# A change to a kernel

A Trainium2 kernel in Tile for eight cores. Each change is traced through the code before it is run; then its result is given, and at the end why.

## The inputs

From the reference program:

~~~python
kernel_name = 'mk_adj_ffn_d1_adj_r2_56a2d4'
~~~

The reference program's inputs, by name, type and shape, before any split over the cores:

~~~text
x: bfloat16 [8, 1024, 128]
adj: bfloat16 [8, 1024, 1024]
nodemask: bfloat16 [8, 1024]
L0_gnn_weight: bfloat16 [5, 128, 128]
L0_gnn_w_ih: bfloat16 [384, 128]
L0_gnn_w_hh: bfloat16 [384, 128]
L0_gnn_b_ih: bfloat16 [384]
L0_gnn_b_hh: bfloat16 [384]
L0_ffn_Wr: bfloat16 [128, 8]
L0_ffn_br: bfloat16 [8]
L0_ffn_W1: bfloat16 [8, 128, 256]
L0_ffn_b1: bfloat16 [8, 256]
L0_ffn_W2: bfloat16 [8, 256, 128]
L0_ffn_b2: bfloat16 [8, 128]
L0_ffn_gamma: bfloat16 [128]
L0_ffn_beta: bfloat16 [128]
~~~

## The kernel

This version passes the check below. Lines that stand in the diff are not repeated here, as marked.

~~~python
import math
from concourse import bass, mybir
from concourse.kernels.custom_comms.operand import get_peer_info
from concourse.libnrt import PhysicalAddress, logical_to_physical_core_id
from concourse.masks import make_identity
ACT = mybir.ActivationFunctionType
ALU = mybir.AluOpType
AX = mybir.AxisListType
ENG = mybir.EngineType
BF = mybir.dt.bfloat16
F32 = mybir.dt.float32
U32 = mybir.dt.uint32
P = 128
N = 1024
NB = 8
NC = 4
CW = 256
E = 8
L = 5
CORES = [list(range(8))]
LN_EPS = 1e-5
EXP_LN_SET = "natural_log_exp_and_others"
def input_shard_spec():
    shard = ("core_a", "core_b", "hbm")
    return {
        "x": (shard, None, None),
        "adj": (shard, None, None),
        "nodemask": (shard, None),
    }
def chip_core(arm, rank):
    logical = arm.logical - arm.logical % 8 + rank
    return PhysicalAddress.from_phys(logical_to_physical_core_id(logical, arm.node_id_4), node_id=arm.node_id_4)
def send(nc, cc, arm, c, every, mine, out_v):
    rank = arm.logical % 8
    if rank:
        to = get_peer_info(arm.pa, chip_core(arm, 0))
        cc.remote_dma(
            every[:, rank, :], mine, remote_sem=cc.sems[c],
            pid=to.peer_pid, routing_id=to.peer_routing_id, dma_engine_mask=to.peer_dma_mask,
        )
        return
    cc.wait_entry_barrier(synchronizes=[every[:]])
    nc.sync.dma_start(out_v[c][:, 0], mine)
    inc = sum(bin(get_peer_info(chip_core(arm, r), arm.pa).peer_dma_mask).count("1") for r in range(1, 8))
    cc.wait_inc(cc.sems[c], inc, acquire=[every[:]])
    nc.sync.dma_start(out_v[c][:, 1:], every[:, 1:])
def kernel(tc, ins, outs):
    nc = tc.nc
    out = outs[0]
    mm = nc.tensor.matmul
    V = nc.vector
    S = nc.scalar
    G = nc.gpsimd
    with (
        tc.sbuf_pool(name="const", bufs=1) as const,
        tc.sbuf_pool(name="work", bufs=2) as work,
        tc.psum_pool(name="psum", bufs=1) as psum,
    ):
        def ps(tag, shape, dt=F32):
            return psum.tile(shape, dt, name="ps" + tag, tag=tag, bufs=2)
        S.preload_act_table_set(EXP_LN_SET)
        load = nc.sync.dma_start
        xs = [const.tile([P, 4, P], BF, name=f"xs{u}") for u in range(2)]
        for u in range(2):
            load(xs[u][:], ins["x"][0].rearrange("(b p) d -> p b d", p=P)[:, 4 * u : 4 * u + 4, :])
        pieces = [(0, 2), (2, 4), (4, 6), (6, 7), (7, 8)]
        adj = [const.tile([P, hi - lo, N], BF, name=f"adj{lo}") for lo, hi in pieces]
        amat = [const.tile([P, hi - lo, N], BF, name=f"amat{lo}") for lo, hi in pieces]
        block = {b: amat[i][:, b - lo, :] for i, (lo, hi) in enumerate(pieces) for b in range(lo, hi)}
        adj_src = ins["adj"][0].rearrange("(b p) j -> p b j", p=P)
        def load_adj(i):
            lo, hi = pieces[i]
            load(adj[i][:], adj_src[:, lo:hi, :])
        wg = [const.tile([P, P], BF, name=f"wg{l}") for l in range(L)]
        wih = const.tile([P, 3, P], BF, name="wih")
        whh = const.tile([P, 3, P], BF, name="whh")
        bias_rows = const.tile([6, P], BF, name="bias_rows")
        load_adj(0)
        load(whh[:], ins["L0_gnn_w_hh"].rearrange("(g c) d -> c g d", c=P))
        load(wih[:], ins["L0_gnn_w_ih"].rearrange("(g c) d -> c g d", c=P))
        load(wg[0][:], ins["L0_gnn_weight"][0])
        load_adj(1)
        load(bias_rows[0:3, :], ins["L0_gnn_b_ih"].rearrange("(g c) -> g c", c=P))
        load(bias_rows[3:6, :], ins["L0_gnn_b_hh"].rearrange("(g c) -> g c", c=P))
        for i in range(2, 5):
            load_adj(i)
        for l in range(1, L):
            load(wg[l][:], ins["L0_gnn_weight"][l])
        rows = const.tile([1, 2 * P + E], BF, name="rows")
        load(rows[:, 0:P], ins["L0_ffn_gamma"][:].unsqueeze(0))
        load(rows[:, P : 2 * P], ins["L0_ffn_beta"][:].unsqueeze(0))
        load(rows[:, 2 * P :], ins["L0_ffn_br"][:].unsqueeze(0))
        wr = const.tile([P, E], BF, name="wr")
# ... lines 94 to 101 stand in the diff
        load(w1[:], ins["L0_ffn_W1"].rearrange("e d f -> d e f"))
        w2 = const.tile([P, E, 2, P], BF, name="w2")
        load(w2[:], ins["L0_ffn_W2"].rearrange("e (g f) d -> f e g d", f=P))
        warm_src = const.tile([P, 512], BF, name="warm_src")
        V.memset(warm_src[:], 0.0)
        ident = const.tile([P, P], BF, name="ident")
        make_identity(nc, ident[:])
        cr = const.tile([P, P + E], BF, name="cr")
        V.tensor_scalar(cr[:, 0:P], ident[:], -1.0 / P, None, op0=ALU.add)
        mean_w = const.tile([P, P], BF, name="mean_w")
        V.memset(mean_w[:], 1.0 / P)
        eps = const.tile([P, 1], F32, name="eps")
        V.memset(eps[:], LN_EPS)
        ones_row = const.tile([1, P], BF, name="ones_row")
        V.memset(ones_row[:], 1.0)
        ones_f = const.tile([P, P], F32, name="ones_f")
# ... lines 118 to 125 stand in the diff
        whhT = const.tile([P, 3, P], BF, name="whhT")
        bias = const.tile([P, 6], F32, name="bias")
        brz = const.tile([P, 2], F32, name="brz")
        b1T = const.tile([P, 2, E], F32, name="b1T")
        gb = const.tile([P, 2 * P], BF, name="gb")
        def warm(n):
            pw = ps("M", [P, 512])
            for i in range(n):
                mm(pw[:], lhsT=warm_src[:, 0:P], rhs=warm_src[:], start=True, stop=True)
        late = []
        def late_weights():
            pb = ps("M", [P, 2, E])
            for g in range(2):
                mm(pb[:, g, :], lhsT=b1r[:, g, :], rhs=ident[0:E, 0:E], start=True, stop=True)
            pc = ps("M", [P, 2 * P + E])
            mm(pc[:, 0 : 2 * P], lhsT=ones_row[:], rhs=rows[:, 0 : 2 * P], start=True, stop=True)
            mm(pc[:, 2 * P :], lhsT=cr[:, 0:P], rhs=wr[:], start=True, stop=True)
            late.extend((pb, pc))
        def late_weights_out():
            pb, pc = late
            V.tensor_copy(b1T[:], pb[:])
            S.copy(gb[:], pc[:, 0 : 2 * P])
            V.tensor_scalar(cr[:, P:], pc[:, 2 * P :], 1.0 / N, None, op0=ALU.mult)
        x1T = [const.tile([P, CW], BF, name=f"x1T{c}") for c in range(NC)]
        hm = [const.tile([P, CW], BF, name=f"hm{c}") for c in range(NC)]
        mcols = [maskT[:, c * CW : (c + 1) * CW] for c in range(NC)]
        def message(l, c, h):
            pm = ps("M", [P, 2, P])
            for k in range(2):
                mm(pm[:, k, :], lhsT=h[c][:, k * P : (k + 1) * P], rhs=wg[l][:], start=True, stop=True)
            ms = work.tile([P, 2, P], BF, name=f"ms{c}")
            return ms, pm
        def message_out(on_dve, ms, pm):
            if on_dve:
                V.tensor_copy(ms[:], pm[:])
            else:
                S.copy(ms[:], pm[:])
        def aggregate(pa, j, c, ms, ks=(0, 1)):
            for k in ks:
                mm(
                    pa[j][:], lhsT=ms[:, k, :], rhs=block[2 * c + k][:, j * 512 : (j + 1) * 512],
                    start=(c == 0 and k == 0), stop=(c == NC - 1 and k == 1),
                )
        def gate_rz(c, h):
            prz = ps("RZ", [P, 2, CW])
            mm(prz[:, 0, :], lhsT=whhT[:, 0, :], rhs=h[c][:], start=True, stop=False, skip_group_check=True)
            mm(prz[:, 1, :], lhsT=whhT[:, 1, :], rhs=h[c][:], start=False, stop=False, skip_group_check=True)
            return prz
        def gate_n(c, h):
            pih = ps("IH", [P, 2, CW])
            mm(pih[:, 1, :], lhsT=whhT[:, 2, :], rhs=h[c][:], start=True, stop=True, skip_group_check=True)
            return pih
        def gate_i(prz, pih, ag):
            mm(prz[:, 0, :], lhsT=wihT[:, 0, :], rhs=ag[:], start=False, stop=False, skip_group_check=True)
            mm(prz[:, 1, :], lhsT=wihT[:, 1, :], rhs=ag[:], start=False, stop=True, skip_group_check=True)
            mm(pih[:, 0, :], lhsT=wihT[:, 2, :], rhs=ag[:], start=False, stop=True, skip_group_check=True)
        def agg_out(pa, c):
# ... lines 183 to 216 stand in the diff
            return v
        def dve3(l, c, v, zh):
# ... lines 219 to 225 stand in the diff
        x1v = [t[:].rearrange("d (p b) -> d b p", b=2) for t in x1T]
        pxn = [None] * NC
        def ln2_center(c):
            pxn[c] = ps("M" if c < 2 else "A", [P, 2, P + E])
            for b in range(2):
                mm(pxn[c][:, b, :], lhsT=x1v[c][:, b, :], rhs=cr[:], start=True, stop=True)
        def ln2_square(c, on_dve):
            if on_dve:
                st = work.tile([P, 2, 6], F32, name="stx")
                for b in range(2):
                    V.bn_stats(st[:, b, :], pxn[c][:, b, 0:P])
                for b in range(2):
                    V.bn_aggr(mvx[:, c, b, :], st[:, b, :])
                return
            for b in range(2):
                junk = work.tile([P, P], BF, name="junk")
                S.activation(
                    junk[:], pxn[c][:, b, 0:P], ACT.Square, scale=P**-0.5, accum_out=mvx[:, c, b, 1:2]
                )
# ... lines 245 to 251 stand in the diff
            V.tensor_scalar(amat[i][:], adj[i][:], 0.0, None, op0=ALU.not_equal)
        warm(5)
        pxc = []
        sq = []
        pvar = []
        rs = []
        def gate_weights(src, dst):
            pt = ps("IH", [P, 3, P], BF)
# ... lines 260 to 312 stand in the diff
        convert(2)
        V.tensor_copy(bias[:], pb[:])
        V.tensor_tensor(brz[:], bias[:, 0:2], bias[:, 3:5], op=ALU.add)
        rz = [None] * NC
        ih = [None] * NC
        for c in range(2):
# ... lines 319 to 325 stand in the diff
        for l in range(L):
# ... lines 327 to 411 stand in the diff
        lnv = work.tile([P, NC * 2], F32, name="lnv")
        S.activation(lnv[:], mvx[:, :, :, 1].rearrange("p c b -> p (c b)"), ACT.Ln, bias=eps[:])
# ... lines 414 to 419 stand in the diff
            rstd[:].rearrange("p c b -> p (c b)").unsqueeze(2).broadcast_to([P, NC * 2, E]), op=ALU.mult,
        )
        part = work.tile([P, E], F32, name="part")
        V.tensor_reduce(part[:], prod[:].rearrange("p s e -> p e s"), axis=AX.X, op=ALU.add)
        pl = ps("RZ", [P, E])
        mm(pl[:], lhsT=ones_row[:], rhs=rows[:, 2 * P :], start=True, stop=False)
        mm(pl[:], lhsT=ones_f[:], rhs=part[:], start=False, stop=True)
# ... lines 427 to 433 stand in the diff
            pn = ps("RZ", [P, 2, CW])
            for i in range(2):
# ... lines 436 to 447 stand in the diff
        sm = work.tile([P, 1], F32, name="sm")
        S.activation(ex[:], pl[:], ACT.Exp, bias=nmx[:], accum_out=sm[:])
        S.preload_act_table(ACT.Gelu)
        ri = work.tile([P, 1], F32, name="ri")
        V.reciprocal(ri[:], sm[:])
        rw = work.tile([P, E], F32, name="rw")
        V.tensor_scalar(rw[:], ex[:], ri[:], None, op0=ALU.mult)
        rwall = work.tile([P, 8, E], F32, name="rwall")
# ... lines 456 to 483 stand in the diff
        tot = work.tile([P, E], F32, name="tot")
        V.tensor_reduce(tot[:], rwall[:].rearrange("p r e -> p e r"), axis=AX.X, op=ALU.add)
        sc = work.tile([P, E], F32, name="sc")
        V.reciprocal(sc[:], tot[:])
        ss = work.tile([P, E], F32, name="ss")
        V.scalar_tensor_tensor(ss[:], sc[:], 1.0 / cap, rwc[:], op0=ALU.min, op1=ALU.mult)
        top = work.tile([P, 8], F32, name="top")
        V.max(top[:], ss[:])
        idx = work.tile([P, 8], U32, name="idx")
# ... lines 493 to 511 stand in the diff
                        p1[:],
                        lhsT=w1[:, bass.ds(e_pe[k], 1), f * P : (f + 1) * P].rearrange("p o f -> p (o f)"),
# ... lines 514 to 623 stand in the diff
~~~

## The check

Each version is built for the chip and then run in the instruction-level simulator with its race detector on. The run must end, and the outputs must be finite and agree with the reference within bounds. A version can fail by a data race, a semaphore race, a deadlock, NaN or inf, wrong values, a read of memory that it has not written, or a refusal by the build. The simulator fills memory that was never written with NaN and refuses most reads of bytes that still belong to an earlier tile. Tile gives a tile its slot at its first write; tiles of one tag take their slots in the order in which the code first writes them, while other ready work may be reordered; a deadlock over slots is found when the kernel is built. The race detector takes semaphore waits and drains, with what follows from them, as order. Queue order serves between TensorE's matmuls and transposes, except in the row-tile case below; on another engine it does not order a compute instruction's write after an earlier compute instruction's read, whatever the distance. It also counts as data races, when nothing orders them, two engines on one PSUM bank and 32-partition quadrant, reads included; two matmuls from different row tiles of one tiling mode into one bank and quadrant; and two Pool instructions in which different Q7 cores both read or both write the same 16 partitions, the cores being counted from each operand's start partition. A wait on an engine's compute instruction covers its earlier compute instructions. Most reads of SBUF or PSUM bytes last written under another tensor's name are refused, padding included.

## Change 1, to the kernel above

~~~diff
--- before.py
+++ after.py
@@ -94,8 +94,8 @@
         load(wr[:], ins["L0_ffn_Wr"][:, :])
         b1r = const.tile([E, 2, P], BF, name="b1r")
         load(b1r[:], ins["L0_ffn_b1"].rearrange("e (g f) -> e g f", f=P))
-        b2r = const.tile([1, E, P], BF, name="b2r")
-        load(b2r[:], ins["L0_ffn_b2"][:, :].unsqueeze(0))
+        b2r = const.tile([E, P], BF, name="b2r")
+        load(b2r[:], ins["L0_ffn_b2"][:, :])
         maskT = const.tile([P, N], BF, name="maskT")
         load(maskT[:], ins["nodemask"][:, :].broadcast_to([P, N]))
         w1 = const.tile([P, E, 2 * P], BF, name="w1")
@@ -118,8 +118,8 @@
         G.memset(ones_f[:], 1.0)
         neghalf = const.tile([P, 2], F32, name="neghalf")
         G.memset(neghalf[:], -0.5)
-        econst = const.tile([P, E], F32, name="econst")
-        G.memset(econst[:], math.e)
+        iota = const.tile([E, 1], F32, name="iota")
+        G.iota(iota[:], pattern=[[0, 1]], base=0, channel_multiplier=1, allow_small_or_imprecise_dtypes=True)
         xT = [const.tile([P, CW], BF, name=f"xT{c}") for c in range(NC)]
         hT = [work.tile([P, CW], BF, name=f"hT{c}") for c in range(NC)]
         wihT = const.tile([P, 3, P], BF, name="wihT")
@@ -183,34 +183,40 @@
             a = work.tile([P, CW], BF, name=f"ag{c}")
             S.copy(a[:], pa[c // 2][:, (c % 2) * CW : (c % 2 + 1) * CW])
             return a
-        def sig(l, c, prz, h):
+        def sig(c, prz):
             r = work.tile([P, CW], BF, name=f"r{c}")
             z = work.tile([P, CW], BF, name=f"z{c}")
             S.activation(r[:], prz[:, 0, :], ACT.Sigmoid, bias=brz[:, 0:1])
             S.activation(z[:], prz[:, 1, :], ACT.Sigmoid, bias=brz[:, 1:2])
+            return r, z
+        def keep(l, c, z, h):
             zh = work.tile([P, CW], BF, name=f"zh{c}")
             G.tensor_tensor(zh[:], z[:], (hm if l == L - 1 else h)[c][:], op=ALU.mult)
-            return r, z, zh
-        def dve1(l, c, r, z, pih):
+            if l == L - 1:
+                zx = work.tile([P, CW], BF, name=f"zx{c}")
+                G.tensor_tensor(zx[:], zh[:], xT[c][:], op=ALU.add)
+                return zx
+            return zh
+        def dve_t(c, pih, r):
             t = work.tile([P, CW], BF, name=f"t{c}")
             V.scalar_tensor_tensor(t[:], pih[:, 1, :], bias[:, 5:6], r[:], op0=ALU.add, op1=ALU.mult)
+            return t
+        def dve_t2(c, pih, t):
+            t2 = work.tile([P, CW], BF, name=f"t2{c}")
+            V.tensor_tensor(t2[:], pih[:, 0, :], t[:], op=ALU.add)
+            return t2
+        def comp(l, c, z):
             zc = work.tile([P, CW], BF, name=f"zc{c}")
             V.tensor_scalar(zc[:], z[:], -1.0, 1.0, op0=ALU.mult, op1=ALU.add)
-            t2 = work.tile([P, CW], BF, name=f"t2{c}")
-            V.tensor_tensor(t2[:], pih[:, 0, :], t[:], op=ALU.add)
             if l == L - 1:
                 zcm = work.tile([P, CW], BF, name=f"zcm{c}")
                 V.tensor_tensor(zcm[:], zc[:], mcols[c], op=ALU.mult)
-                zc = zcm
-            return t2, zc
+                return zcm
+            return zc
         def tanh(c, t2):
             nn = work.tile([P, CW], BF, name=f"nn{c}")
             S.activation(nn[:], t2[:], ACT.Tanh, bias=bias[:, 2:3])
             return nn
-        def residual(c, zh):
-            zx = work.tile([P, CW], BF, name=f"zx{c}")
-            V.tensor_tensor(zx[:], zh[:], xT[c][:], op=ALU.add)
-            return zx
         def dve2(c, zc, nn):
             v = work.tile([P, CW], BF, name=f"v{c}")
             V.tensor_tensor(v[:], zc[:], nn[:], op=ALU.mult)
@@ -219,7 +225,36 @@
             dst = x1T[c] if l == L - 1 else work.tile([P, CW], BF, name=f"hT{c}")
             V.tensor_tensor(dst[:], v[:], zh[:], op=ALU.add)
             return dst
-        xcn = [const.tile([P, 2, P], BF, name=f"xcn{c}") for c in range(NC)]
+        w2c = const.tile([P, E, 2, 2 * P], BF, name="w2c")
+        b2c = const.tile([E, 2 * P], BF, name="b2c")
+        def times_gamma(lo, hi):
+            n = hi - lo
+            V.tensor_tensor(
+                w2c[:, lo:hi, :, P:].rearrange("f e g d -> f (e g) d"),
+                w2c[:, lo:hi, :, 0:P].rearrange("f e g d -> f (e g) d"),
+                gb[:, 0:P].unsqueeze(1).broadcast_to([P, 2 * n, P]), op=ALU.mult,
+            )
+        def experts_centre(l):
+            lo = 2 * l
+            src = w2[:, lo : lo + 2].rearrange("f e g d -> f (e g) d")
+            nm = work.tile([P, 4], F32, name="nm")
+            V.tensor_reduce(nm[:], src, axis=AX.X, op=ALU.add)
+            V.tensor_scalar(nm[:], nm[:], 1.0 / P, None, op0=ALU.mult)
+            V.tensor_tensor(
+                w2c[:, lo : lo + 2, :, 0:P].rearrange("f e g d -> f (e g) d"), src,
+                nm[:].unsqueeze(2).broadcast_to([P, 4, P]), op=ALU.subtract,
+            )
+            if l:
+                times_gamma(lo - 2, lo)
+            if l == 3:
+                times_gamma(lo, lo + 2)
+            if l == 2:
+                nb = work.tile([E, 1], F32, name="nb")
+                V.tensor_reduce(nb[:], b2r[:], axis=AX.X, op=ALU.add)
+                V.tensor_scalar(nb[:], nb[:], -1.0 / P, None, op0=ALU.mult)
+                V.tensor_scalar(b2c[:, 0:P], b2r[:], nb[:], None, op0=ALU.add)
+                V.tensor_tensor(b2c[:, P:], b2c[:, 0:P], gb[0:E, 0:P], op=ALU.mult)
+        xcn = [const.tile([P, 2, 2 * P], BF, name=f"xcn{c}") for c in range(NC)]
         lgt = const.tile([P, NC, 2, E], F32, name="lgt")
         mvx = const.tile([P, NC, 2, 2], F32, name="mvx")
         rstd = const.tile([P, NC, 2], F32, name="rstd")
@@ -245,7 +280,7 @@
         def ln2_logit(c):
             V.tensor_copy(lgt[:, c], pxn[c][:, :, P:])
         def ln2_out(c):
-            S.copy(xcn[c][:], pxn[c][:, :, 0:P])
+            S.copy(xcn[c][:, :, 0:P], pxn[c][:, :, 0:P])
         ordered = tc.manual_schedule(engines={ENG.PE, ENG.Activation, ENG.DVE, ENG.Pool})
         ordered.__enter__()
         def convert(i):
@@ -260,53 +295,62 @@
             for g in range(3):
                 nc.tensor.transpose(pt[:, g, :], src[:, g, :], ident[:])
             V.tensor_copy(dst[:], pt[:])
+        px = []
         for u in range(2):
-            px = ps("IH", [P, 4, P], BF)
+            px.append(ps("IH", [P, 4, P], BF))
             for k in range(4):
-                nc.tensor.transpose(px[:, k, :], xs[u][:, k, :], ident[:])
+                nc.tensor.transpose(px[u][:, k, :], xs[u][:, k, :], ident[:])
+        for u in range(2):
             pc = ps("RZ", [P, 2, CW])
             for i in range(2):
                 c = 2 * u + i
-                V.tensor_copy(xT[c][:], px[:, 2 * i : 2 * i + 2, :].rearrange("p k q -> p (k q)"))
+                V.tensor_copy(xT[c][:], px[u][:, 2 * i : 2 * i + 2, :].rearrange("p k q -> p (k q)"))
                 mm(pc[:, i, :], lhsT=cr[:, 0:P], rhs=xT[c][:], start=True, stop=True)
             pxc.append(pc)
             s = work.tile([P, 2, CW], BF, name="sq")
             S.activation(s[:], pc[:], ACT.Square)
             sq.append(s)
-        convert(0)
-        for u in range(2):
+        lnt = []
+        def x_var(u):
             pv = ps("A", [P, 512])
             mm(pv[:], lhsT=mean_w[:], rhs=sq[u][:].rearrange("p i q -> p (i q)"), start=True, stop=True)
             pvar.append(pv)
-            ln = work.tile([P, 512], F32, name="lnx")
-            S.activation(ln[:], pvar[u][:], ACT.Ln, bias=eps[:])
-            r = work.tile([P, 2, CW], F32, name="rsx")
-            S.activation(r[:].rearrange("p i q -> p (i q)"), ln[:], ACT.Exp, scale=-0.5)
-            rs.append(r)
+        def x_ln(u):
+            lnt.append(work.tile([P, 512], F32, name="lnx"))
+            S.activation(lnt[u][:], pvar[u][:], ACT.Ln, bias=eps[:])
+        def x_exp(u):
+            rs.append(work.tile([P, 2, CW], F32, name="rsx"))
+            S.activation(rs[u][:].rearrange("p i q -> p (i q)"), lnt[u][:], ACT.Exp, scale=-0.5)
+        def normal_x(c):
+            V.tensor_tensor(hT[c][:], pxc[c // 2][:, c % 2, :], rs[c // 2][:, c % 2, :], op=ALU.mult)
+        x_var(0)
+        x_ln(0)
+        x_var(1)
+        convert(0)
+        x_exp(0)
+        x_ln(1)
+        x_exp(1)
         gate_weights(whh, whhT)
         gate_weights(wih, wihT)
         warm(2)
         ms = [None] * NC
         pms = [None] * NC
-        def normal_x(c):
-            V.tensor_tensor(hT[c][:], pxc[c // 2][:, c % 2, :], rs[c // 2][:, c % 2, :], op=ALU.mult)
         normal_x(0)
         normal_x(1)
-        convert(1)
         for c in range(2):
             ms[c], pms[c] = message(0, c, hT)
-            message_out(False, ms[c], pms[c])
+            message_out(True, ms[c], pms[c])
         normal_x(2)
         normal_x(3)
-        warm(1)
+        convert(1)
         pa = [ps("A", [P, 512]) for j in range(2)]
         aggregate(pa, 0, 0, ms[0])
         aggregate(pa, 1, 0, ms[0])
-        aggregate(pa, 0, 1, ms[1])
-        aggregate(pa, 1, 1, ms[1])
         for c in range(2, NC):
             ms[c], pms[c] = message(0, c, hT)
             message_out(False, ms[c], pms[c])
+        aggregate(pa, 0, 1, ms[1])
+        aggregate(pa, 1, 1, ms[1])
         S.preload_act_table(ACT.Sigmoid)
         pb = ps("M", [P, 6])
         mm(pb[:], lhsT=bias_rows[:], rhs=ident[0:6, 0:6], start=True, stop=True)
@@ -319,7 +363,7 @@
             rz[c] = gate_rz(c, hT)
             ih[c] = gate_n(c, hT)
         aggregate(pa, 0, 2, ms[2])
-        aggregate(pa, 1, 2, ms[2])
+        aggregate(pa, 1, 2, ms[2], ks=(0,))
         convert(3)
         convert(4)
         aggregate(pa, 0, 3, ms[3])
@@ -327,85 +371,107 @@
             last = l == L - 1
             ag = [agg_out(pa, 0), agg_out(pa, 1), None, None]
             new = [None] * NC
+            aggregate_tail = lambda: (aggregate(pa, 1, 2, ms[2], ks=(1,)), aggregate(pa, 1, 3, ms[3]))
             gate_i(rz[0], ih[0], ag[0])
             gate_i(rz[1], ih[1], ag[1])
-            aggregate(pa, 1, 3, ms[3])
-            s0 = sig(l, 0, rz[0], hT)
-            t2_0, zc0 = dve1(l, 0, s0[0], s0[1], ih[0])
-            s1 = sig(l, 1, rz[1], hT)
-            if l == 2:
+            aggregate_tail()
+            rz[2] = None
+            r0, z0 = sig(0, rz[0])
+            t0 = dve_t(0, ih[0], r0)
+            t20 = dve_t2(0, ih[0], t0)
+            r1, z1 = sig(1, rz[1])
+            t1 = dve_t(1, ih[1], r1)
+            zh0 = keep(l, 0, z0, hT)
+            zh1 = keep(l, 1, z1, hT)
+            zc0 = comp(l, 0, z0)
+            nn0 = tanh(0, t20)
+            t21 = dve_t2(1, ih[1], t1)
+            zc1 = comp(l, 1, z1)
+            ag[2] = agg_out(pa, 2)
+            ag[3] = agg_out(pa, 3)
+            nn1 = tanh(1, t21)
+            if l == 1:
                 late_weights_out()
             rz[2] = gate_rz(2, hT)
             rz[3] = gate_rz(3, hT)
-            nn0 = tanh(0, t2_0)
-            t2_1, zc1 = dve1(l, 1, s1[0], s1[1], ih[1])
-            ag[2] = agg_out(pa, 2)
-            ag[3] = agg_out(pa, 3)
-            zh0 = residual(0, s0[2]) if last else s0[2]
+            ih[2] = gate_n(2, hT)
+            gate_i(rz[2], ih[2], ag[2])
             v0 = dve2(0, zc0, nn0)
             new[0] = dve3(l, 0, v0, zh0)
-            nn1 = tanh(1, t2_1)
-            ih[2] = gate_n(2, hT)
-            gate_i(rz[2], ih[2], ag[2])
-            ih[3] = gate_n(3, hT)
-            s2 = sig(l, 2, rz[2], hT)
-            zh1 = residual(1, s1[2]) if last else s1[2]
-            v1 = dve2(1, zc1, nn1)
             nms = [None] * NC
             if not last:
-                nms[0], pm = message(l + 1, 0, new)
-                message_out(True, nms[0], pm)
+                nms[0], pm0 = message(l + 1, 0, new)
+            ih[3] = gate_n(3, hT)
             gate_i(rz[3], ih[3], ag[3])
+            v1 = dve2(1, zc1, nn1)
+            if not last:
+                message_out(True, nms[0], pm0)
             new[1] = dve3(l, 1, v1, zh1)
-            if last:
-                ln2_center(0)
-                ln2_center(1)
-            t2_2, zc2 = dve1(l, 2, s2[0], s2[1], ih[2])
-            s3 = sig(l, 3, rz[3], hT)
+            r2, z2 = sig(2, rz[2])
+            r3, z3 = sig(3, rz[3])
+            zh2 = keep(l, 2, z2, hT)
+            zh3 = keep(l, 3, z3, hT)
             if l == L - 2:
                 for c in range(2):
                     G.tensor_tensor(hm[c][:], new[c][:], mcols[c], op=ALU.mult)
             if not last:
+                nrz = [gate_rz(0, new), None, None, None]
+                nih = [None] * NC
+                nms[1], pm1 = message(l + 1, 1, new)
+                message_out(False, nms[1], pm1)
                 npa = [ps("A", [P, 512]) for j in range(2)]
                 aggregate(npa, 0, 0, nms[0])
-                nms[1], pm = message(l + 1, 1, new)
-                message_out(False, nms[1], pm)
                 aggregate(npa, 1, 0, nms[0])
                 aggregate(npa, 0, 1, nms[1])
                 aggregate(npa, 1, 1, nms[1])
-            nn2 = tanh(2, t2_2)
-            t2_3, zc3 = dve1(l, 3, s3[0], s3[1], ih[3])
-            zh2 = residual(2, s2[2]) if last else s2[2]
+            else:
+                ln2_center(0)
+                ln2_center(1)
+                ln2_square(0, False)
+            t2 = dve_t(2, ih[2], r2)
+            t22 = dve_t2(2, ih[2], t2)
+            t3 = dve_t(3, ih[3], r3)
+            zc2 = comp(l, 2, z2)
+            nn2 = tanh(2, t22)
+            t23 = dve_t2(3, ih[3], t3)
+            zc3 = comp(l, 3, z3)
+            nn3 = tanh(3, t23)
+            if not last:
+                nrz[1] = gate_rz(1, new)
+                nih[0] = gate_n(0, new)
             v2 = dve2(2, zc2, nn2)
             new[2] = dve3(l, 2, v2, zh2)
-            if last:
-                ln2_square(0, False)
-            nn3 = tanh(3, t2_3)
-            if not last:
-                nrz = [gate_rz(0, new), None, None, None]
-                nih = [gate_n(0, new), None, None, None]
-                nms[2], pm = message(l + 1, 2, new)
-                message_out(False, nms[2], pm)
-                nrz[1] = gate_rz(1, new)
-                nih[1] = gate_n(1, new)
-            zh3 = residual(3, s3[2]) if last else s3[2]
             v3 = dve2(3, zc3, nn3)
             new[3] = dve3(l, 3, v3, zh3)
             if l == L - 2:
                 for c in range(2, NC):
                     G.tensor_tensor(hm[c][:], new[c][:], mcols[c], op=ALU.mult)
             if not last:
-                nms[3], pm = message(l + 1, 3, new)
-                message_out(False, nms[3], pm)
+                nms[2], pm2 = message(l + 1, 2, new)
+                message_out(False, nms[2], pm2)
+                nih[1] = gate_n(1, new)
+                nms[3], pm3 = message(l + 1, 3, new)
+                message_out(False, nms[3], pm3)
                 aggregate(npa, 0, 2, nms[2])
                 aggregate(npa, 0, 3, nms[3])
-                if l == 1:
+                if l == 0:
                     late_weights()
-                aggregate(npa, 1, 2, nms[2])
+                aggregate(npa, 1, 2, nms[2], ks=(0,))
                 hT, ms, pa, rz, ih = new, nms, npa, nrz, nih
+                experts_centre(l)
         S.preload_act_table_set(EXP_LN_SET)
         ln2_center(2)
         ln2_center(3)
+        x1b = [const.tile([P, 4, P], BF, name=f"x1b{q}") for q in range(2)]
+        px1 = []
+        for q in range(2):
+            px = ps("IH", [P, 4, P], BF)
+            for i in range(2):
+                for b in range(2):
+                    nc.tensor.transpose(px[:, 2 * i + b, :], x1v[2 * q + i][:, b, :], ident[:])
+            px1.append(px)
+        def x1_natural(q):
+            V.tensor_tensor(x1b[q][:], px1[q][:], gb[:, P:].unsqueeze(1).broadcast_to([P, 4, P]), op=ALU.add)
         ln2_square(2, True)
         ln2_square(3, True)
         ln2_square(1, False)
@@ -414,6 +480,7 @@
         S.activation(rstd[:].rearrange("p c b -> p (c b)"), lnv[:], ACT.Exp, scale=-0.5)
         for c in range(NC):
             ln2_logit(c)
+        x1_natural(0)
         prod = work.tile([P, NC * 2, E], F32, name="prod")
         V.tensor_tensor(
             prod[:], lgt[:].rearrange("p c b e -> p (c b) e"),
@@ -427,7 +494,7 @@
         dg = [const.tile([P, 2, P], BF, name=f"dg{c}") for c in range(NC)]
         xn2T = [const.tile([P, 2, CW], BF, name=f"xn2T{q}") for q in range(2)]
         def diagonal(c):
-            eng = V if c < 2 else G
+            eng = G if c == 3 else V
             for b in range(2):
                 eng.tensor_scalar(dg[c][:, b, :], ident[:], rstd[:, c, b : b + 1], None, op0=ALU.mult)
         def normal(q):
@@ -436,12 +503,19 @@
                 for b in range(2):
                     c = 2 * q + i
                     mm(
-                        pn[:, i, b * P : (b + 1) * P], lhsT=xcn[c][:, b, :], rhs=dg[c][:, b, :],
+                        pn[:, i, b * P : (b + 1) * P], lhsT=xcn[c][:, b, 0:P], rhs=dg[c][:, b, :],
                         start=True, stop=True,
                     )
-            return pn
+            S.copy(xn2T[q][:], pn[:])
+        def xcn_gamma(c):
+            V.tensor_tensor(
+                xcn[c][:, :, P:], xcn[c][:, :, 0:P], gb[:, 0:P].unsqueeze(1).broadcast_to([P, 2, P]), op=ALU.mult
+            )
         for c in range(NC):
             ln2_out(c)
+        diagonal(3)
+        x1_natural(1)
+        diagonal(0)
         nmx = work.tile([P, 1], F32, name="nmx")
         V.tensor_reduce(nmx[:], pl[:], axis=AX.X, op=ALU.max, negate=True)
         ex = work.tile([P, E], F32, name="ex")
@@ -456,28 +530,16 @@
         with tc.collective(replica_groups=CORES, shared_outs=[rwall[:]], sems=1) as cc:
             inc = cc.remote_dma_broadcast_einops(rwall[:], rw[:], remote_sem=cc.sems[0], repeat="R p f -> S p R f")
             cc.wait_inc(cc.sems[0], inc, acquire=[rwall[:]])
-        diagonal(0)
-        diagonal(1)
-        warm(2)
-        pn0 = normal(0)
         cap = float(math.ceil(8 * N * 1.25 / E)) / N
         rwc = work.tile([P, E], F32, name="rwc")
+        diagonal(1)
         V.tensor_scalar(rwc[:], rw[:], cap, None, op0=ALU.mult)
-        V.tensor_copy(xn2T[0][:], pn0[:])
         diagonal(2)
-        diagonal(3)
-        pn1 = normal(1)
-        x1b = [const.tile([P, 4, P], BF, name=f"x1b{q}") for q in range(2)]
-        px1 = []
-        for q in range(2):
-            px = ps("M", [P, 4, P], BF)
-            for i in range(2):
-                for b in range(2):
-                    nc.tensor.transpose(px[:, 2 * i + b, :], x1v[2 * q + i][:, b, :], ident[:])
-            px1.append(px)
-        pw = ps("A", [P, 512])
-        for i in range(4):
-            mm(pw[:], lhsT=warm_src[:, 0:P], rhs=warm_src[:], start=True, stop=True)
+        xcn_gamma(0)
+        warm(2)
+        normal(0)
+        warm(3)
+        normal(1)
         every = [const.tile([P, 8, CW], BF, name=f"every{c}") for c in range(NC)]
         sends = tc.collective(replica_groups=CORES, shared_outs=[t[:] for t in every], sems=NC)
         cs = sends.__enter__()
@@ -493,19 +555,36 @@
         V.max_index(idx[:], top[:], ss[:])
         sh = work.tile([P, E], F32, name="sh")
         V.tensor_scalar(sh[:], top[:], top[:, 0:1], None, op0=ALU.subtract)
+        th = work.tile([P, E], F32, name="th")
+        S.activation(th[:], sh[:], ACT.Tanh, scale=0.5)
+        def expert(engine, k):
+            return nc.values_load(
+                idx[0:1, k : k + 1], engines=[engine], min_val=0, max_val=E - 1,
+                skip_runtime_bounds_check_because="max_index of a row of 8 values is within 0..7",
+            )
+        e_pe = [expert(ENG.PE, 0), None]
+        e_ac = [expert(ENG.Activation, k) for k in range(2)]
+        e_dv = [expert(ENG.DVE, k) for k in range(2)]
+        idf = work.tile([E, 2], F32, name="idf")
+        V.tensor_copy(idf[:], idx[0:E, 0:2])
+        hot = work.tile([E, 2], F32, name="hot")
+        V.tensor_tensor(hot[:], idf[:], iota[:].broadcast_to([E, 2]), op=ALU.is_equal)
+        dn = work.tile([P, E], F32, name="dn")
+        V.tensor_scalar(dn[:], th[:], -1.0, 1.0, op0=ALU.mult, op1=ALU.add)
+        V.reciprocal(dn[:], dn[:])
         ex2 = work.tile([P, E], F32, name="ex2")
-        G.tensor_tensor(ex2[:], econst[:], sh[:], op=ALU.pow)
-        V.tensor_copy(xn2T[1][:], pn1[:])
-        e_dv = [V.value_load(idx[0:1, k : k + 1], min_val=0, max_val=E - 1) for k in range(2)]
+        sm2 = work.tile([P, 1], F32, name="sm2")
+        V.scalar_tensor_tensor(ex2[:], th[:], 1.0, dn[:], op0=ALU.add, op1=ALU.mult, accum_out=sm2[:])
+        ri2 = work.tile([P, 1], F32, name="ri2")
+        V.reciprocal(ri2[:], sm2[:])
+        df = work.tile([P, 1], F32, name="df")
+        V.tensor_scalar(df[:], ex2[:, 0:1], ex2[:, 1:2], ri2[:], op0=ALU.subtract, op1=ALU.mult)
         hid = [const.tile([P, 4, 512], BF, name=f"hid{q}") for q in range(2)]
-        e_pe = []
-        e_ac = []
         pf = [[], []]
         for q in range(2):
             for k in range(2):
-                if q == 0:
-                    e_pe.append(nc.tensor.value_load(idx[0:1, k : k + 1], min_val=0, max_val=E - 1))
-                    e_ac.append(S.value_load(idx[0:1, k : k + 1], min_val=0, max_val=E - 1))
+                if e_pe[k] is None:
+                    e_pe[k] = expert(ENG.PE, k)
                 for f in range(2):
                     p1 = ps("RZ" if f == 0 else "IH", [P, 512])
                     mm(
@@ -514,110 +593,86 @@
                         rhs=xn2T[q][:].rearrange("p i q -> p (i q)"), start=True, stop=True,
                     )
                     pf[q].append(p1)
-        def gelu(q, n, lo, hi):
+        def gelu(c, n):
+            q, lo = c // 2, (c % 2) * CW
             k, f = n // 2, n % 2
             S.activation(
-                hid[q][:, n, lo:hi], pf[q][n][:, lo:hi], ACT.Gelu,
+                hid[q][:, n, lo : lo + CW], pf[q][n][:, lo : lo + CW], ACT.Gelu,
                 bias=b1T[:, f, bass.ds(e_ac[k], 1)],
             )
-        for n in range(4):
-            gelu(0, n, 0, 512)
-        for i in range(2):
+        t2w = work.tile([P, 1], F32, name="t2w")
+        gelu(0, 0)
+        S.activation(t2w[:], df[:], ACT.Tanh, scale=0.5)
+        for n in range(1, 4):
+            gelu(0, n)
+        for c in range(1, NC):
             for n in range(4):
-                gelu(1, n, i * CW, (i + 1) * CW)
-        def x1_natural(q):
-            V.tensor_tensor(x1b[q][:], px1[q][:], gb[:, P:].unsqueeze(1).broadcast_to([P, 4, P]), op=ALU.add)
-        x1_natural(0)
-        sm2 = work.tile([P, 1], F32, name="sm2")
-        V.tensor_reduce(sm2[:], ex2[:], axis=AX.X, op=ALU.add)
-        ri2 = work.tile([P, 1], F32, name="ri2")
-        V.reciprocal(ri2[:], sm2[:])
-        df = work.tile([P, 1], F32, name="df")
-        V.tensor_scalar(df[:], ex2[:, 1:2], ex2[:, 0:1], ri2[:], op0=ALU.subtract, op1=ALU.mult)
-        ed = work.tile([P, 1], F32, name="ed")
-        G.tensor_tensor(ed[:], econst[:, 0:1], df[:], op=ALU.pow)
-        x1_natural(1)
-        dn = work.tile([P, 1], F32, name="dn")
-        V.tensor_scalar(dn[:], ed[:], 1.0, None, op0=ALU.add)
+                gelu(c, n)
+        xcn_gamma(1)
         tw = work.tile([P, 2], F32, name="tw")
-        V.reciprocal(tw[:, 0:1], dn[:])
-        V.tensor_tensor(tw[:, 1:2], tw[:, 0:1], ed[:], op=ALU.mult)
+        V.tensor_scalar(tw[:, 0:1], t2w[:], 0.5, 0.5, op0=ALU.mult, op1=ALU.add)
+        V.tensor_scalar(tw[:, 1:2], t2w[:], -0.5, 0.5, op0=ALU.mult, op1=ALU.add)
         w2s = []
         for k in range(2):
-            wk = work.tile([P, 2, P], BF, name=f"w2s{k}")
+            wk = work.tile([P, 2, 2 * P], BF, name=f"w2s{k}")
             V.tensor_scalar(
-                wk[:].unsqueeze(1), w2[:, bass.ds(e_dv[k], 1), :, :], tw[:, k : k + 1], None, op0=ALU.mult
+                wk[:].unsqueeze(1), w2c[:, bass.ds(e_dv[k], 1), :, :], tw[:, k : k + 1], None, op0=ALU.mult
             )
             w2s.append(wk)
-        b2a = work.tile([1, P], F32, name="b2a")
-        V.tensor_scalar(b2a[:].unsqueeze(1), b2r[:, bass.ds(e_dv[0], 1), :], tw[0:1, 0:1], None, op0=ALU.mult)
-        b2w = work.tile([1, P], BF, name="b2w")
-        V.scalar_tensor_tensor(
-            b2w[:].unsqueeze(1), b2r[:, bass.ds(e_dv[1], 1), :], tw[0:1, 1:2], b2a[:].unsqueeze(1),
-            op0=ALU.mult, op1=ALU.add,
-        )
-        py = [None, None]
-        def y_start(q):
-            py[q] = ps("A", [P, 4, P])
-            for i in range(2):
+        wc = work.tile([E, 2], F32, name="wc")
+        V.tensor_tensor(wc[:], hot[:], tw[0:E, :], op=ALU.mult)
+        wcol = work.tile([E, 1], BF, name="wcol")
+        V.tensor_tensor(wcol[:], wc[:, 0:1], wc[:, 1:2], op=ALU.add)
+        xcn_gamma(2)
+        xcn_gamma(3)
+        py = [None] * NC
+        def second(c):
+            q, lo = c // 2, (c % 2) * CW
+            py[c] = ps("A" if c < 2 else "M", [P, 2, 2 * P])
+            for b in range(2):
+                mm(
+                    py[c][:, b, :], lhsT=dg[c][:, b, :], rhs=xcn[c][:, b, :],
+                    start=(b == 0), stop=False, skip_group_check=True,
+                )
+            for b in range(2):
+                mm(
+                    py[c][:, b, :], lhsT=wcol[:].broadcast_to([E, P]), rhs=b2c[:],
+                    start=False, stop=False, skip_group_check=True,
+                )
+            for n in range(4):
                 for b in range(2):
                     mm(
-                        py[q][:, 2 * i + b, :], lhsT=dg[2 * q + i][:, b, :], rhs=xcn[2 * q + i][:, b, :],
-                        start=(i == 0 and b == 0), stop=False, skip_group_check=True,
+                        py[c][:, b, :], lhsT=hid[q][:, n, lo + b * P : lo + (b + 1) * P],
+                        rhs=w2s[n // 2][:, n % 2, :], start=False, stop=(n == 3), skip_group_check=True,
                     )
-            for s in range(4):
-                mm(py[q][:, s, :], lhsT=ones_row[:], rhs=b2w[:], start=False, stop=False, skip_group_check=True)
-        def y_add(q, n, slots):
-            for s in slots:
-                mm(
-                    py[q][:, s, :], lhsT=hid[q][:, n, s * P : (s + 1) * P], rhs=w2s[n // 2][:, n % 2, :],
-                    start=False, stop=(n == 3), skip_group_check=True,
-                )
         out_v = out.rearrange("r (c p b) d -> c p r (b d)", c=NC, b=2)
-        st3 = [None] * NC
+        r3 = [None] * NC
         def ln3_stats(c):
-            q, i = c // 2, c % 2
             st = work.tile([P, 2, 6], F32, name="st")
             mv = work.tile([P, 2, 2], F32, name="mv")
             for b in range(2):
-                V.bn_stats(st[:, b, :], py[q][:, 2 * i + b, :])
+                V.bn_stats(st[:, b, :], py[c][:, b, 0:P])
             for b in range(2):
                 V.bn_aggr(mv[:, b, :], st[:, b, :])
+            r3[c] = work.tile([P, 2], F32, name="r3")
             ve = work.tile([P, 2], F32, name="ve")
             V.tensor_scalar(ve[:], mv[:, :, 1], LN_EPS, None, op0=ALU.add)
-            r3 = work.tile([P, 2], F32, name="r3")
-            G.tensor_tensor(r3[:], ve[:], neghalf[:], op=ALU.pow)
-            yg = work.tile([P, 2, P], BF, name="yg")
-            for b in range(2):
-                V.scalar_tensor_tensor(
-                    yg[:, b, :], py[q][:, 2 * i + b, :], mv[:, b, 0:1], gb[:, 0:P],
-                    op0=ALU.subtract, op1=ALU.mult,
-                )
-            st3[c] = r3, yg
+            G.tensor_tensor(r3[c][:], ve[:], neghalf[:], op=ALU.pow)
         def ln3_out(c):
             q, i = c // 2, c % 2
-            r3, yg = st3[c]
             fin = work.tile([P, 2, P], BF, name=f"fin{c}")
             for b in range(2):
                 V.scalar_tensor_tensor(
-                    fin[:, b, :], yg[:, b, :], r3[:, b : b + 1], x1b[q][:, 2 * i + b, :],
+                    fin[:, b, :], py[c][:, b, P:], r3[c][:, b : b + 1], x1b[q][:, 2 * i + b, :],
                     op0=ALU.mult, op1=ALU.add,
                 )
             flat = fin[:].rearrange("p b d -> p (b d)")
             for arm in tc.SwitchCoreId([ENG.Pool, ENG.SP]):
                 send(nc, cs, arm, c, every[c], flat, out_v)
-        y_start(0)
-        for n in range(4):
-            y_add(0, n, range(4))
-        y_start(1)
-        for n in range(4):
-            y_add(1, n, range(2))
-        for n in range(4):
-            y_add(1, n, range(2, 4))
-        ln3_stats(0)
         for c in range(NC):
-            if c + 1 < NC:
-                ln3_stats(c + 1)
+            second(c)
+        for c in range(NC):
+            ln3_stats(c)
             ln3_out(c)
         sends.__exit__(None, None, None)
         ordered.__exit__(None, None, None)
~~~

### Trace

1. Hunks in order.
   - b2r becomes [E, P]. econst gives way to iota [E, 1].
   - sig, keep, dve_t, dve_t2 and comp replace the older helpers, and zx moves to Pool.
   - w2c [P,8,2,256], b2c [8,256] and experts_centre are new. xcn widens to 256 columns, and ln2_out writes its lower half.
   - The prologue is reordered: px, x_var/x_ln/x_exp, converts and messages.
   - The layer loop is reordered over tags RZ, IH, M and A. late_weights moves to l = 0 and its evacuation to l = 1.
   - The x1 transposes move to IH. diagonal, normal and xcn_gamma move.
   - The router softmax uses Tanh, and expert indices come through values_load.
   - hid is filled per c. py becomes four tiles of [P,2,256], and ln3 reads the gamma half.

2. Prologue slots, two per tag. IH: px[0], px[1], then pt for whh and pt for wih. The third needs px[0] free; its readers `V.tensor_copy(xT[c][:], px[u]...)` are written earlier. RZ: pc0 and pc1, read by Square and normal_x(0..3); gate_rz(0) comes after all four. A: pv0 and pv1 are read by x_ln, then pa. M: pm0 and pm1 are emptied by DVE before messages 2 and 3. Each dependence points backward in program order, so the fixed engine orders form no cycle here.

3. Is amat read before conversion? Pieces are (0,2),(2,4),(4,6),(6,7),(7,8). aggregate c=0 uses blocks 0 and 1 after convert(0); c=1 uses 2 and 3 after the moved convert(1); c=2 follows convert(2); c=3 follows convert(3) and convert(4). All are written first.

4. Is the split sum complete? pa[1] receives c=0, c=1, then c=2 with ks=(0,). At loop top `aggregate_tail()` adds c=2 k=1 and c=3, whose k=1 carries stop. The lambda runs at once, on the current pa and ms. The trip-end code for l = 0..3 does the same on npa. agg_out(pa, 2) and (pa, 3) follow the tail. Eight products land, with one start.

5. Loop slots, any trip. rz[2] takes rz[0]'s slot after sig(0); rz[3] follows sig(1); nrz[0] follows sig(2); nrz[1] follows sig(3). ih[2] needs dve_t(0) and dve_t2(0), both earlier; ih[3] needs the same for 1, with dve_t2(1) before agg_out(2). nih[0] follows dve_t2(2), and nih[1] follows dve_t2(3). npa[0] needs agg_out 0 and 1; npa[1] needs 2 and 3. No first write precedes its predecessor's last reader.

6. M around late_weights: at the end of l=0, pb and pc take the slots of pm2 and pm3, each already copied. At l=1 `late_weights_out()` stands before message(2, 0), so pm0 has a free slot. gb exists when experts_centre(1) calls times_gamma(0, 2).

7. Does w2c get every expert? l=0..3 centre pairs 0-1, 2-3, 4-5 and 6-7. Gamma: l=1 does 0-2, l=2 does 2-4, l=3 does 4-6 and then 6-8. b2c is built at l=2, after gb. The merge (e g) has e stride 512 and g stride 256, so it is one step of 256. All 8×2×256 columns are written.

8. Last layer: keep gives z·hm, then zx = zh + xT on Pool, bf16 in SBUF and start partition 0 throughout, so each core meets its own 16 partitions. hm[0..3] are written at l=3. ln2_center(0) and (1) read x1T[0] and x1T[1] after dve3.

9. Epilogue slots. px1 in IH follows ih[2] and ih[3] of l=4; x1_natural(0) and (1) empty it before the pf tiles. warm(2) and warm(3) in M follow pxn[0] and pxn[1], whose last readers are the ln2_out copies. pxn[2], pxn[3] in A precede py[0], py[1]. RZ: pl, pn0, pn1, each emptied before pf[0].

10. pf[1]'s first writes stand before the gelus that free pf[0]. Is there a cycle? ACT runs the Gelus for c=0 and c=1, which need only pf[0], and t2w, which needs df. df needs th, earlier on ACT, and DVE work that awaits neither pf[1] nor the PE matmuls behind it. PE then writes pf[1][n] after gelu(1, n); ACT's gelu(2, 0) waits on that. The chain runs one way.

11. normal(0) needs dg[0] and dg[1]: diagonal(0) precedes nmx and diagonal(1) precedes warm(2). normal(1) has diagonal(2) on DVE and diagonal(3) on Pool earlier. xcn's gamma half: calls 0..3 all precede second(0).

12. py: 2×256 fp32 is 2048 bytes, one bank. start is true only at b=0. The Trainium skill's PSUM page says first_mm clears the bank's bits and a matmul without it overwrites where they are clear, so b=1 begins cleanly, then bias and four hid products accumulate. K=8 and K=128 operands all start at partition 0, so no second row tile position appears. wcol broadcast is a step-0 stationary; the TensorE page's column step range for Fast Weight Load includes 0.

13. Values. exp(x) = (1+tanh(x/2))/(1−tanh(x/2)): th ≤ 0, so dn = 1−th lies in [1, 2) and nothing divides by zero. tw0 = 0.5+0.5·tanh(df/2), with df's sign reversed from the old form, equals the old 1/(1+e^df_old). accum_out on scalar_tensor_tensor must sum; the Trainium skill's accounts do not settle its reduce operator, so some risk remains. hot compares idx rows, equal on all partitions since ones_f spreads pl, with the partition number; wcol therefore selects b2c rows.

14. LN3: xcn is centred by cr, w2c and b2c by their own means, so py[:, b, 0:P] has mean near zero. Omitting the mean subtraction is consistent; the gamma half times r3 plus x1b gives the former formula up to rounding. Each STT has one PSUM input, the engine's limit per the PSUM page.

15. r3 shares its tag name with r{c} at c=3, in two rotating slots. The four new r3 tiles are each read by their ln3_out before the slot returns.

16. pow(c+1) now sits on Pool behind send(c). On rank 0 it may wait for peers' send c, but peers' sends need only the ready signal, not rank 0's later rows. No loop between cores shows. SBUF growth is about 12 KiB, and the large tiles stay far below 208 KiB.

17. Forecast: no fault is established. The riskiest access is pf[1] reusing slots ahead of its Gelus, closed by the order `for c in range(1, NC)` starting at c=1. Residual doubts are the values_load call form and accum_out's operator. A pass is expected.

Verdict before the run: it passes the check (chance of passing: 77 in 100).

### Result

The version passed the check.

## Why change 1 passed

A near version read memory that it had not written, or went out of bounds:

~~~text
concourse.bass_interp.WorkerFailure: Worker process crashed during simulation: 1 (exit code 1), 3 (exit code 1), 4 (exit code 1), 5 (exit code 1), 6 (exit code 1), 7 (exit code 1)
Worker 1 raised RuntimeError: Attempt to read data for sbuf tensor w2c_199 (id: 64) accessed memory that's partially uninitialized
(The other workers' errors are in this exception's `raised`, and on stderr.)
~~~

From that version to this one:

~~~diff
--- before.py
+++ after.py
@@ -247,4 +247,6 @@
             if l:
                 times_gamma(lo - 2, lo)
+            if l == 3:
+                times_gamma(lo, lo + 2)
             if l == 2:
                 nb = work.tile([E, 1], F32, name="nb")
@@ -622,4 +624,6 @@
         wcol = work.tile([E, 1], BF, name="wcol")
         V.tensor_tensor(wcol[:], wc[:, 0:1], wc[:, 1:2], op=ALU.add)
+        xcn_gamma(2)
+        xcn_gamma(3)
         py = [None] * NC
         def second(c):
@@ -668,6 +672,4 @@
         for c in range(NC):
             second(c)
-        xcn_gamma(2)
-        xcn_gamma(3)
         for c in range(NC):
             ln3_stats(c)
~~~

The place most likely to break was the gamma half of `w2c`. `experts_centre(l)` runs for l = 0 to 3 and writes columns `0:P` for the expert pairs 0-1, 2-3, 4-5 and 6-7. The gamma half `P:` lags one trip, because `times_gamma(lo - 2, lo)` sits under `if l:`: l = 1 covers experts 0-1, l = 2 covers 2-3, and l = 3 covers 4-5. Experts 6-7 are covered only by `if l == 3: times_gamma(lo, lo + 2)`, that is `times_gamma(6, 8)`.

The near version lacks those two lines, so 128 columns in each of two slots per expert stayed unwritten for experts 6 and 7. The only instruction that reads those columns is the scaling of `w2c[:, bass.ds(e_dv[k], 1), :, :]`, which takes all 256 columns of a chosen expert; the message names `w2c_199` as partially uninitialized. It does not name the reading instruction, but `times_gamma` reads only columns `0:P`, so no other reader fits. Six workers are listed; a choice of 6 or 7 by those cores is likely too.

The diff also moves `xcn_gamma(2)` and `xcn_gamma(3)` ahead of `second(c)`. Left after it, `second(2)` and `second(3)` would have read the unwritten half of `xcn[2]` and `xcn[3]`; the message reports only `w2c`, so the run does not show that second fault.

The rule comes from the check and the message: for most reads of SBUF or PSUM, the bytes must be written first, under the same tensor's name. `gb` is also ready in time, since `late_weights_out()` at l = 1 precedes `experts_centre(1)`.

On a chip. No chip run of this version is shown, and a pass in the simulator leaves that open.

The trace in hindsight. Step 7 decided it, by counting the trips through l = 3, and step 11 checked the order of the `xcn_gamma` calls, which the near version also had wrong. Step 1 is false in listing `xcn_gamma` among what moves: the change introduces it. Step 16 is false twice. "On rank 0 it may wait for peers' send c": `cc.wait_inc` executes nothing and holds no engine, so it does not hold the Pool `pow`; later accesses of `every[c]` wait. "SBUF growth is about 12 KiB": w2c 8192, b2c 512, xcn 2048 and w2s 2048 are added; b2r 1792, b2a 1024, b2w 512 and yg 1024 go, so the large tiles grow 8448 bytes. The claim "far below 208 KiB" in step 16 rested on a total that was never formed; the build fitted. The pass settles, for the simulator, step 13's doubt on `accum_out` and step 17's on the `values_load` form.

To carry over. When a change builds a table in a loop and one half of it lags a trip behind, run the last trip by hand and check that the final slice is written before a runtime index can select it.
